# A change to a kernel

A Trainium2 kernel in raw Bass. Each change is traced through the code before it is run; then its result is given, and at the end why.

## The inputs

From the reference program:

~~~python
kernel_name = 'mk_xattn_ffn_d1_seqx_r8_9f8753'
~~~

The reference program's inputs, by name, type and shape:

~~~text
x: float32 [8, 256, 128]
ctx_512: float32 [8, 1601, 64]
L0_xattn_Wq: float32 [128, 128]
L0_xattn_bq: float32 [128]
L0_xattn_Wk: float32 [64, 128]
L0_xattn_bk: float32 [128]
L0_xattn_Wv: float32 [64, 128]
L0_xattn_bv: float32 [128]
L0_ffn_norm_weight: float32 [128]
L0_ffn_router_w: float32 [8, 128]
L0_ffn_sw1: float32 [128, 512]
L0_ffn_sb1: float32 [512]
L0_ffn_sw2: float32 [512, 128]
L0_ffn_sb2: float32 [128]
L0_ffn_ew1: float32 [8, 128, 512]
L0_ffn_eb1: float32 [8, 512]
L0_ffn_ew2: float32 [8, 512, 128]
L0_ffn_eb2: float32 [8, 128]
~~~

## The kernel

This version passes the check below. Parts that the changes do not touch are left out, as marked.

~~~python
from contextlib import ExitStack
import concourse.bass as bass
from concourse import mybir
F32 = mybir.dt.float32
F32R = mybir.dt.float32r
ALU = mybir.AluOpType
ACT = mybir.ActivationFunctionType
AX = mybir.AxisListType.X
P = 128
def wait(eng, sem, value):
    if not (isinstance(value, int) and value <= 0):
        eng.wait_ge(sem, value)
class Chain:
    def __init__(self, eng, sem):
        self.eng, self.sem, self.base, self.n = eng, sem, 0, 0
    def step(self, ins):
        ins.then_inc(self.sem, 1)
        self.n += 1
        self.eng.wait_ge(self.sem, self.base + self.n)
    def enter(self, i, per_round):
        self.first, self.per_round = self.n, per_round
        self.base = (i - 1) * per_round
    def leave(self, rounds):
        assert self.n == self.first + self.per_round, (self.n - self.first, self.per_round)
        self.base, self.n = 0, self.first + rounds * self.per_round
def xattn_moe_kernel(nc, x, ctx, Wq, bq, Wk, bk, Wv, bv, nw, router_w, sw1, sb1, sw2, sb2,
                     ew1, eb1, ew2, eb2, out):
    B, LQ, D = x.shape
    NK, KD = ctx.shape[1:]
    E, _, H = ew1.shape
    T = B * LQ
    NT = T // P
    HB = H // P
    KT = NK // P
    TAIL = NK - KT * P
    TAILE = TAIL + TAIL % 2
    NKT = KT + 1
    NE = E + 1
    CH = 512
    NC = T // CH
    SH = NC * HB
    TOPK = 2
    KJ = TOPK * NT
    SLT = TOPK * T // P + E - 1
    SLW = SLT + SLT % 2
    NCOL = HB + 4
    PAIRS = B // 2
    assert D == P and LQ == 2 * P and 2 * KD == P and T % CH == 0 and B % 2 == 0
    GROUPS = [(a, min(a + 4, NKT)) for a in range(0, NKT, 4)]
    NG = len(GROUPS)
    def tile_rows(j):
        return P if j < KT else TAIL
    xt = x.rearrange("b (s p) d -> p (b s) d", p=P)
    ot = out.rearrange("b (s p) d -> p (b s) d", p=P)
    yn_d = nc.dram_tensor("normed_scratch", (T + 1, D), F32, kind="Internal").ap()
    eo_d = nc.dram_tensor("expert_out_scratch", (TOPK * T + SLT * P, D), F32, kind="Internal").ap()
    with ExitStack() as st:
        def sb(name, shape, dt=F32, ctx_=None):
            return (ctx_ or st).enter_context(nc.sbuf_tensor(name, shape, dt))
        def sem(name):
            return st.enter_context(nc.semaphore(name))
# ... lines 62 to 64 left out
        W = sb("W", [P, 2, NE, 2 * H], F32R)
        Wh, Wl = W[:, 0], W[:, 1]
        ident = sb("ident", [P, P])
        cols = sb("cols", [P, NCOL])
        B1, BQ, BK, NW, SB2 = 0, HB, HB + 1, HB + 2, HB + 3
        sharedT = sb("sharedT", [P, T])
# ... lines 71 to 114 left out
        pr = sb("pr", [P, NT, E])
# ... lines 116 to 122 left out
        both = sb("both", [P, NT, E], F32R)
        first = sb("first", [P, NT, E])
        PAD = NT // 2
        sums = [sb(f"sums{i}", [P, PAD + NT, E]) for i in range(4)]
        before = sb("before", [P, NT, E], F32R)
        msum = sb("msum", [P, E], F32R)
        cw = [sb(f"cw{i}", [P, NT, E]) for i in range(3)]
        wts = sb("wts", [P, TOPK, NT])
        den = sb("den", [P, NT])
# ... lines 132 to 142 left out
        upper = [sb("upper", [P, P]), sb("upperR", [P, P], F32R)]
        ones = [sb("ones", [P, P]), sb("onesR", [P, P], F32R)]
        io1 = sb("io1", [P, P])
        io128 = sb("io128", [P, SLW])
        iden = sb("iden", [P, KJ])
        junk = sb("junk", [P, SLW])
        ixg = sb("ixg", [P, SLW], mybir.dt.uint32)
        ixs = sb("ixs", [P, SLW], mybir.dt.uint32)
        SLG = (SLT + 6) // 4
        epad = sb("epad", [1, SLG + 1, 4])
        eights = sb("eights", [1, 6])
        epack = [sb("epack", [1, SLG, 4]), sb("epack2", [1, SLG, 2]), sb("epack3", [1, 2, SLG])]
        expert_of = sb("expert_of", [1, SLG], mybir.dt.int32)
        row_in = [sb(f"row_in{i}", [P, 1], mybir.dt.uint32) for i in range(2)]
        row_out = [sb(f"row_out{i}", [P, 1], mybir.dt.uint32) for i in range(2)]
        xg = [sb(f"xg{i}", [P, D]) for i in range(2)]
        txh = [sb(f"txh{i}", [P, P], F32R) for i in range(2)]
        txl = [sb(f"txl{i}", [P, P], F32R) for i in range(2)]
        ylo = [sb(f"ylo{i}", [P, D]) for i in range(2)]
        ysb = [sb(f"ysb{i}", [P, D]) for i in range(2)]
        b1B = sb("b1B", [P, E, H])
        b2raw = sb("b2raw", [1, E, D])
        b2r = sb("b2r", [1, E, 2, D], F32R)
        ph2 = ExitStack()
        hot_lo = sb("hot_lo", [P, KJ, P], F32R, ph2)
        hot = sb("hot", [P, KJ, SLW], F32, ph2)
        hot_id = sb("hot_id", [P, KJ, SLW], F32R, ph2)
        ph2.close()
        eo = sb("eo", [P, TOPK, NT, D])
        ps = st.enter_context(nc.psum_tensor("ps", [P, 8, 512], F32))
        S = ps[:, 0:4, :].rearrange("p a b -> p (a b)")
        PT = [ps[:, 4, :], ps[:, 5, :]]
        PV = ps[0:KD, 6, 0:LQ]
        MI = ps[:, 7, :]
        x_in0, x_in1, setup_in = sem("x_in0"), sem("x_in1"), sem("setup_in")
        ctx_in = [sem("ctx_in0"), sem("ctx_in1")]
        cpv_in = [sem("cpv_in0"), sem("cpv_in1")]
        w_in = [sem("w_in0"), sem("w_in1")]
# ... lines 181 to 188 left out
        ln1, ln2 = sem("ln1"), sem("ln2")
        cT_full, cT_out = sem("cT_full"), sem("cT_out")
        xnT_full, xnT_out = sem("xnT_full"), sem("xnT_out")
        q_full, qh_out, q_out = sem("q_full"), sem("qh_out"), sem("q_out")
        s_done = sem("s_done")
        bias_done = sem("bias_done")
        exp_done = sem("exp_done")
        pt_full = sem("pt_full")
        pt0_out, pt1_out = sem("pt0_out"), sem("pt1_out")
        pv_done, oT_out = sem("pv_done"), sem("oT_out")
        o_done, x1_out = sem("o_done"), sem("x1_out")
        yT_full, yTh_out, yT_out = sem("yT_full"), sem("yTh_out"), sem("yT_out")
        lg_full = sem("lg_full")
        xb_out, bqk_out, rinv_out = sem("xb_out"), sem("bqk_out"), sem("rinv_out")
        nexp, sel_out, pos_full, slots_out = sem("nexp"), sem("sel_out"), sem("pos_full"), sem("slots_out")
        b2_hi = sem("b2_hi")
        hot_out, hot_id_out, inv_full, tables = sem("hot_out"), sem("hot_id_out"), sem("inv_full"), sem("tables")
        equal_out, ties_out = sem("equal_out"), sem("ties_out")
        iotas, iotas_r = sem("iotas"), sem("iotas_r")
        yn_st, bias_in, eo_in = sem("yn_st"), sem("bias_in"), [sem(f"eo_in{c}") for c in range(4)]
        up_done, relu_out, split_out = sem("up_done"), sem("relu_out"), sem("split_out")
        down_done = sem("down_done")
        shared_out, sT_full = sem("shared_out"), sem("sT_full")
        rows_out = sem("rows_out")
        gathered, scattered = [sem("gathered0"), sem("gathered1")], [sem("scattered0"), sem("scattered1")]
        tx_full, txh_out, txl_out, tup_full, tup_out = sem("tx_full"), sem("txh_out"), sem("txl_out"), sem("tup_full"), sem("tup_out")
        th_full, thh_out, thl_out, td_full, ty_half, ty_out = sem("th_full"), sem("thh_out"), sem("thl_out"), sem("td_full"), sem("ty_half"), sem("ty_out")
        wts_out, weighed0, weighed1 = sem("wts_out"), sem("weighed0"), sem("weighed1")
        comb_out, out_st = sem("comb_out"), sem("out_st")
        def there(i):
            return not isinstance(i, int) or 0 <= i < SLT
        def experts(eng, h):
            v = eng.value_load(expert_of[0:1, bass.ts(h, 1)], min_val=0, max_val=8 ** 6 - 1)
            return {f: eng.snap((v // 8 ** (f + 2)) % 8 if f > -2 else v % 8, min_val=0, max_val=E - 1) for f in range(-2, 4)}
        def slot_tiles(eng, cycle, load=True):
            def four(h):
                e = experts(eng, h) if load else {}
                for n in range(4):
                    cycle(4 * h + n, n % 2, {-2: e.get(n - 2), 0: e.get(n)}, 2 * h + n // 2)
            four(0)
            with eng.Fori(1, SLT // 4) as h:
                four(h)
            for h in range(SLT // 4, (SLT + 6) // 4):
                four(h)
        PROJECT_AT, ROUTER_AT, YT_AT, LOGITS_AT, TIES_AT, COUNTS_AT, SLOTS_AT = 0, 1, 1, 2, 4, 8, 11
        block = st.enter_context(nc.Block())
        @block.sync
        def _(sp):
            def load_keys(dst, b, done):
                nc.sync.dma_start(dst[:, 0:KT, :], ctx[b, 0:KT * P, :].rearrange("(p j) d -> p j d", j=KT)).then_inc(done, 16)
                nc.sync.dma_start(dst[0:TAIL, KT, :], ctx[b, KT * P:NK, :]).then_inc(done, 16)
            def load_weights(w1, w2, u):
                nc.sync.dma_start(wraw[u][:, 0:H], w1).then_inc(w_in[u], 16)
                nc.sync.dma_start(wraw[u][:, H:2 * H].rearrange("p (j o) -> p j o", j=HB),
                                  w2.rearrange("(j p) o -> p j o", p=P)).then_inc(w_in[u], 16)
            nc.sync.dma_start(xa[:, 0:4, :], xt[:, 0:4, :]).then_inc(x_in0, 16)
            sp.wait_ge(consts, 1)
            load_keys(craw[0], 0, ctx_in[0])
            nc.sync.dma_start(wq_s[:], Wq).then_inc(setup_in, 16)
            nc.sync.dma_start(wk_s[:], Wk).then_inc(setup_in, 16)
            nc.sync.dma_start(rows[0:HB, :], sb1.rearrange("(j p) -> j p", p=P)).then_inc(setup_in, 16)
            for r, v in ((BQ, bq), (BK, bk), (NW, nw), (SB2, sb2)):
                nc.sync.dma_start(rows[r:r + 1, :], v.rearrange("(a p) -> a p", a=1)).then_inc(setup_in, 16)
            nc.sync.dma_start(rw_s[:], router_w).then_inc(setup_in, 16)
            nc.sync.dma_start(wv_s[:], Wv).then_inc(setup_in, 16)
            nc.sync.dma_start(bvB[:], bv.partition_broadcast(P)).then_inc(setup_in, 16)
            nc.sync.dma_start(yn_d[T:T + 1, :], zrow[:]).then_inc(bias_in, 16)
            load_keys(craw[1], 1, ctx_in[1])
            nc.sync.dma_start(xa[:, 4:NT, :], xt[:, 4:NT, :]).then_inc(x_in1, 16)
            load_weights(sw1, sw2, 0)
            load_weights(ew1[0], ew2[0], 1)
            load_keys(cpv[0], 0, cpv_in[0])
            load_keys(cpv[1], 1, cpv_in[1])
            def store_normed(b):
                sp.wait_ge(ln2, b + 1)
                nc.sync.dma_start(yn_d[bass.ts(b, LQ), :].rearrange("(s p) d -> p s d", p=P), yn[:]).then_inc(yn_st, 16)
            def batch(b, u, last):
                if not last:
                    wait(sp, c_split, b + 1)
                    load_keys(craw[u], b + 2, ctx_in[u])
                if not (isinstance(b, int) and b < 2):
                    store_normed(b - 2)
                if not (last and u == 1):
                    wait(sp, w_split, b + 1)
                    load_weights(ew1[b + 1], ew2[b + 1], u)
                if not (isinstance(b, int) and (b == 0 or b == B - 1)):
                    wait(sp, pv_done, b)
                    load_keys(cpv[1 - u], b + 1, cpv_in[1 - u])
            batch(0, 0, False)
            batch(1, 1, False)
            with sp.Fori(1, PAIRS - 1) as i:
                batch(2 * i, 0, False)
                batch(2 * i + 1, 1, False)
            batch(B - 2, 0, True)
            batch(B - 1, 1, True)
            store_normed(B - 2)
            store_normed(B - 1)
            sp.wait_ge(x1_out, B)
            nc.sync.dma_start(b1B[:], eb1.partition_broadcast(P)).then_inc(bias_in, 16)
            nc.sync.dma_start(b2raw[:], eb2.rearrange("(a e) d -> a e d", a=1)).then_inc(bias_in, 16)
            sp.wait_ge(scattered[0], 16 * ((SLT + 1) // 2))
            sp.wait_ge(scattered[1], 16 * (SLT // 2))
            for c in range(4):
                for k in range(TOPK):
                    t = slice(c * NT // 4, (c + 1) * NT // 4)
                    nc.sync.dma_start(eo[:, k, t, :], eo_d[k * T:(k + 1) * T, :].rearrange(
                        "(t p) d -> p t d", p=P)[:, t, :]).then_inc(eo_in[c], 16)
            for c in range(4):
                t = slice(c * NT // 4, (c + 1) * NT // 4)
                sp.wait_ge(comb_out, c + 1)
                nc.sync.dma_start(ot[:, t, :], xa[:, t, :]).then_inc(out_st, 16)
            sp.wait_ge(out_st, 16 * 4)
        @block.gpsimd
        def _(pool):
            ch = Chain(pool, pool_chain)
# ... lines 304 to 306 left out
            gp.memset(craw[1][:, KT, :], 0.0).then_inc(consts, 1)
            ch.step(gp.memset(ident[:], 0.0))
            gp.affine_select(out=ident[:], in_=ident[:], compare_op=ALU.not_equal, fill=1.0, base=0,
                             pattern=[[-1, P]], channel_multiplier=1).then_inc(consts, 1)
            gp.memset(eps1[:], 1e-5)
            gp.memset(eps2[:], 1e-8)
            ch.step(gp.memset(mhalf[:], -0.5))
            def split_ctx(b, k):
                pool.wait_ge(c_hi, b + 1)
                gp.tensor_tensor(cnat[:, :, KD:2 * KD], craw[k][:], cnat[:, :, 0:KD].bitcast(F32),
                                 ALU.subtract).then_inc(c_split, 1)
            def split_weights(n, e, u):
                pool.wait_ge(w_hi, n + 1)
                gp.tensor_tensor(Wl[:, e, :], wraw[u][:], Wh[:, e, :].bitcast(F32), ALU.subtract).then_inc(w_split, 1)
            def norm1(b):
                wait(pool, xnT_full, b)
                t = bass.ts(b, 2)
                ch.step(gp.tensor_tensor(xn[:], xa[:, t, :], mv1[:, t, 0:1].broadcast_to([P, 2, D]), ALU.subtract))
                gp.tensor_tensor(xn[:], xn[:], rstd1[:, 1, t].unsqueeze(2).broadcast_to([P, 2, D]),
                                 ALU.mult).then_inc(ln1, 1)
                gp.tensor_tensor(xa[:, t, :], xa[:, t, :],
                                 bvB[:].unsqueeze(1).broadcast_to([P, 2, D]), ALU.add).then_inc(xb_out, 1)
            def norm2(b):
                pool.wait_ge(stats2_out, b + 1)
# ... lines 331 to 341 left out
                gp.tensor_tensor(yn[:], yn[:], lnt[:, 0, :].unsqueeze(2).broadcast_to([P, 2, D]),
                                 ALU.mult).then_inc(ln2, 1)
            def rstd(t):
                ch.step(gp.tensor_tensor(rstd1[:, 0, t], mv1[:, t, 1], eps1[:, t], ALU.add))
                ch.step(gp.tensor_tensor(rstd1[:, 1, t], rstd1[:, 0, t], mhalf[:, t], ALU.pow))
# ... lines 347 to 355 left out
            def cycle(b, k):
                if not (isinstance(b, int) and b >= B - 2):
                    norm1(b + 2)
                if not (isinstance(b, int) and b < 2):
                    norm2(b - 2)
                split_weights(b, E if isinstance(b, int) and b == 0 else b - 1, k)
                if not (isinstance(b, int) and b >= B - 2):
                    split_ctx(b + 2, k)
# ... lines 364 to 391 left out
            gp.iota(junk[:], pattern=[[P, SLW]], base=TOPK * T + 1, channel_multiplier=1,
                    allow_small_or_imprecise_dtypes=True).then_inc(iotas, 1)
            pool.wait_ge(split_out, LOGITS_AT)
            for n in range(LOGITS_AT, SH):
                if n == TIES_AT:
                    pool.wait_ge(equal_out, 1)
                    gp.tensor_tensor(rk[0][:], rk[0][:], lowi[:].unsqueeze(1).broadcast_to([P, NT, E, E]),
                                     ALU.mult).then_inc(ties_out, 1)
                if n == SLOTS_AT:
                    pool.wait_ge(hot_out, 1)
                    gp.tensor_tensor(hot_id[:], hot[:], iden[:].unsqueeze(2).broadcast_to([P, KJ, SLW]),
                                     ALU.mult).then_inc(hot_id_out, 1)
                pool.wait_ge(relu_out, n + 1)
                gp.tensor_tensor(hl[n % HB][:], rl[n % 2][:], hh[n % HB][:].bitcast(F32),
                                 ALU.subtract).then_inc(split_out, 1)
            def gather(q):
                gp.indirect_dma_start(xg[q][:], None, yn_d, bass.IndirectOffsetOnAxis(row_in[q][:], 0)).then_inc(gathered[q], 16)
            def scatter(q):
                gp.indirect_dma_start(eo_d, bass.IndirectOffsetOnAxis(row_out[q][:], 0), ysb[q][:], None).then_inc(scattered[q], 16)
            def cycle(i, q, e, h):
                if there(i + 2):
                    pool.wait_ge(rows_out, i + 3)
                    gp.nop(nofuse=True)
                    gather(q)
                if there(i - 3):
                    pool.wait_ge(ty_out, i - 2)
                    gp.nop(nofuse=True)
                    scatter(1 - q)
            pool.wait_ge(yn_st, 16 * B)
            pool.wait_ge(bias_in, 16 * 3)
            pool.wait_ge(rows_out, 2)
            gather(0)
            gather(1)
            slot_tiles(pool, cycle, load=False)
            pool.wait_ge(wts_out, 1)
            for c in range(4):
                pool.wait_ge(eo_in[c], 32)
                t = slice(c * NT // 4, (c + 1) * NT // 4)
                gp.tensor_tensor(eo[:, 1, t, :], eo[:, 1, t, :],
                                 wts[:, 1, t].unsqueeze(2).broadcast_to([P, NT // 4, D]), ALU.mult).then_inc(weighed1, 1)
        @block.scalar
        def _(act):
            a = nc.scalar
            act.wait_ge(setT, 4)
            a.copy(wqT[:], ps[:, 0, 0:D]).then_inc(setT_out, 1)
            a.copy(cols[:], ps[:, 2, 0:NCOL]).then_inc(setT_out, 1)
            a.copy(rwT[:], ps[:, 3, 0:E]).then_inc(setT_out, 1)
            act.wait_ge(setM, 3)
            a.copy(wqk[:], ps[:, 0, 0:2 * KD + 1]).then_inc(setM_out, 1)
            def ctx_groups(b, k, gs):
                for g in gs:
                    j0, j1 = GROUPS[g]
                    act.wait_ge(cT_full, NG * b + g + 1)
                    w = (j1 - j0) * P if j1 <= KT else TAILE
                    a.copy(cT[k][:, j0 * P:j0 * P + w], PT[g % 2][:, 0:w]).then_inc(cT_out, 1)
            def queriesT(b):
                act.wait_ge(xnT_full, b + 1)
                a.copy(xnT[:], MI[:, 0:LQ]).then_inc(xnT_out, 1)
            def queries(b, k):
                act.wait_ge(q_full, b + 1)
                a.activation(qh[k][:], MI[:, 0:LQ], ACT.Identity, bias=bqk[:, 0:1]).then_inc(qh_out, 1)
            def ctx_hi(b, k):
                wait(act, ctx_in[k], (b + (2 - k)) * 16)
                wait(act, cT_full, NG * b)
                a.copy(cnat[:, :, 0:KD], craw[k][:]).then_inc(c_hi, 1)
            def weights_hi(n, e, u):
                wait(act, w_in[u], (n + (2 - u)) * 16)
                a.copy(Wh[:, e, :], wraw[u][:]).then_inc(w_hi, 1)
            def exps(g, k, s):
                act.wait_ge(bias_done, g + 1)
                a.activation(probs[s][:, 0:1024], S[:, 0:1024], ACT.Exp, bias=nbias[s][:],
                             accum_out=rsum[k][:, s, 0:1]).then_inc(exp_done, 1)
                a.activation(probs[s][:, 1024:NK], S[:, 1024:NK], ACT.Exp, bias=nbias[s][:],
                             accum_out=rsum[k][:, s, 1:2]).then_inc(exp_done, 1)
            def prob_groups(b, k, ns):
                for n in ns:
                    j0, j1 = GROUPS[n]
                    act.wait_ge(pt_full, NG * (2 * b + 1) + n + 1)
                    r = tile_rows(j1 - 1)
                    a.copy(pT[k][0:r, j0:j1, P:2 * P],
                           PT[n % 2][0:r, 0:(j1 - j0) * P].rearrange("p (a b) -> p a b", b=P)).then_inc(pt1_out, 1)
            def attn_out(b):
                act.wait_ge(pv_done, b + 1)
                a.copy(oT[:], PV).then_inc(oT_out, 1)
            def normedT(b):
                act.wait_ge(yT_full, b + 1)
                a.activation(xTh[:, bass.ts(b, LQ)], MI[:, 0:LQ], ACT.Copy, scale=cols[:, NW:NW + 1]).then_inc(yTh_out, 1)
            ctx_hi(0, 0)
            ctx_groups(0, 0, range(NG))
            ctx_hi(1, 1)
            act.wait_ge(bqk_out, 1)
            queriesT(0)
            queries(0, 0)
# ... lines 485 to 521 left out
            def relu_shared(n):
                j, bias = n % HB, cols[:, B1 + n % HB:B1 + n % HB + 1]
                act.wait_ge(up_done, n + 1)
                wait(act, down_done, n - 3)
                a.activation(hh[j][:], ps[:, j, :], ACT.Relu, bias=bias)
                wait(act, split_out, n - 1)
                a.activation(rl[n % 2][:], ps[:, j, :], ACT.Relu, bias=bias).then_inc(relu_out, 1)
            def shared(c):
                act.wait_ge(down_done, HB * (c + 1))
                a.activation(sharedT[:, c * CH:(c + 1) * CH], ps[:, 4 + c % 2, :], ACT.Identity,
                             bias=cols[:, SB2:SB2 + 1]).then_inc(shared_out, 1)
            for n in range(SH):
                relu_shared(n)
# ... lines 535 to 538 left out
                if n == LOGITS_AT:
                    act.wait_ge(lg_full, 1)
                    a.activation(pr[:].rearrange("p t e -> p (t e)"), ps[:, 6, 384:384 + NT * E], ACT.Exp,
                                 scale=-1.0).then_inc(nexp, 1)
            shared(NC - 1)
            def cycle(i, q, e, h):
                if there(i + 1):
                    tile_x(i + 1, 1 - q)
                if there(i - 2):
                    act.wait_ge(td_full, i - 1)
                    a.copy(ylo[q][:], ps[:, 5 + q, D:2 * D]).then_inc(ty_half, 1)
                if there(i):
                    act.wait_ge(th_full, i + 1)
                    a.activation(hh[q][:], ps[:, 3 + q, :], ACT.Relu).then_inc(thh_out, 1)
            def tile_x(i, q):
                act.wait_ge(tx_full, i + 1)
                wait(act, tup_full, i - 1)
                a.activation(txh[q][:], ps[:, 7 * q, 0:P], ACT.Copy, scale=cols[:, NW:NW + 1]).then_inc(txh_out, 1)
            tile_x(0, 0)
            slot_tiles(act, cycle, load=False)
            act.wait_ge(wts_out, 1)
            for c in range(4):
                act.wait_ge(eo_in[c], 32)
                for t in range(c * NT // 4, (c + 1) * NT // 4):
                    last = a.activation(eo[:, 0, t, :], eo[:, 0, t, :], ACT.Copy, scale=wts[:, 0, t:t + 1])
                last.then_inc(weighed0, 1)
        @block.tensor
        def _(pe):
            mm, tr = nc.tensor.matmul, nc.tensor.transpose
            pe.wait_ge(consts, 2)
            pe.wait_ge(setup_in, 16 * 10)
            tr(ps[:, 0, 0:D], wq_s[:], ident[:]).then_inc(setT, 1)
            tr(ps[:, 1, 0:KD], wk_s[:], ident[0:KD, 0:KD]).then_inc(setT, 1)
            tr(ps[:, 2, 0:NCOL], rows[:], ident[0:NCOL, 0:NCOL]).then_inc(setT, 1)
            tr(ps[:, 3, 0:E], rw_s[:], ident[0:E, 0:E]).then_inc(setT, 1)
            pe.wait_ge(setT_out, 6)
            mm(ps[:, 0, 0:2 * KD + 1], wqT[:], wk2T[:], start=True, stop=True).then_inc(setM, 1)
            mm(ps[:, 1, 0:1], wk2T[:, 0:2 * KD], cols[:, BQ:BQ + 1], start=True, stop=True).then_inc(setM, 1)
            mm(ps[:, 2, 0:1], bqrep[:], cols[:, BK:BK + 1], start=True, stop=True).then_inc(setM, 1)
            def ctx_groups(b, gs):
                for g in gs:
# ... lines 580 to 593 left out
            def queriesT(b):
                pe.wait_ge(ln1, b + 1)
                wait(pe, x1_out, b - 3)
                wait(pe, q_out, b)
                for s in range(2):
                    last = tr(MI[:, s * P:(s + 1) * P], xn[:, s, :], ident[:])
                last.then_inc(xnT_full, 1)
            def queries(b):
                pe.wait_ge(xnT_out, b + 1)
                mm(MI[:, 0:LQ], wqk[:, 0:2 * KD], xnT[:], start=True, stop=True)
                for s in range(2):
                    last = mm(MI[:, LQ + s:LQ + s + 1], xnT[:, s * P:(s + 1) * P], wqk[:, 2 * KD:2 * KD + 1],
                              start=True, stop=True)
                last.then_inc(q_full, 1)
# ... lines 608 to 638 left out
            def attend(b, k, j0, j1):
                if j0 == 0:
                    pe.wait_ge(pt0_out, NG * (b + 1))
                    pe.wait_ge(pt1_out, NG * (b + 1))
                    pe.wait_ge(cpv_in[k], (b + 2 - k) * 16)
                    wait(pe, oT_out, b)
                for j in range(j0, j1):
                    r = tile_rows(j)
                    last = mm(PV, cpv[k][0:r, j, :], pT[k][0:r, j, :], start=(j == 0), stop=(j == NKT - 1))
                if j1 == NKT:
                    last.then_inc(pv_done, 1)
            def project(b):
                pe.wait_ge(oT_out, b + 1)
                wait(pe, yT_out, b)
                pe.wait_ge(q_out, min(b + 4, B) if isinstance(b, int) else b + 4)
                for s in range(2):
                    last = mm(MI[:, s * P:(s + 1) * P], oT[:, s * P:(s + 1) * P], wv_s[:], start=True, stop=True)
                last.then_inc(o_done, 1)
            def normedT(b, queries_read, projections_read):
                pe.wait_ge(ln2, b + 1)
                pe.wait_ge(q_out, queries_read)
                pe.wait_ge(x1_out, projections_read)
                wait(pe, yT_out, b)
                for s in range(2):
                    last = tr(MI[:, s * P:(s + 1) * P], yn[:, s, :], ident[:])
                last.then_inc(yT_full, 1)
            def router(t0, t1):
                for t in range(t0, t1):
                    lg, x_t = ps[:, 6, 384 + t * E:384 + (t + 1) * E], slice(t * P, (t + 1) * P)
                    mm(lg, xTh[:, x_t], rwTh[:], start=True, stop=False)
                    mm(lg, xTl[:, x_t], rwTh[:], start=False, stop=False)
                    last = mm(lg, xTh[:, x_t], rwTl[:], start=False, stop=True)
                return last
# ... lines 672 to 684 left out
                def attend_before(j0, j1):
                    if not first:
                        attend(b - 1, 1 - k, j0, j1)
# ... lines 688 to 721 left out
            LAG = 3
            def up(n, e, j, xs):
                wait(pe, relu_out, n - 3)
                w = slice(j * P, (j + 1) * P)
                mm(ps[:, j, :], Wh[:, e, w], xTh[:, xs], start=True, stop=False)
                mm(ps[:, j, :], Wh[:, e, w], xTl[:, xs], start=False, stop=False)
                mm(ps[:, j, :], Wl[:, e, w], xTh[:, xs], start=False, stop=True).then_inc(up_done, 1)
            def down(n, e, j, y):
                pe.wait_ge(split_out, n + 1)
                w = slice(H + j * P, H + (j + 1) * P)
                mm(ps[:, y, :], Wh[:, e, w], hh[j][:], start=(j == 0), stop=False)
                mm(ps[:, y, :], Wl[:, e, w], hh[j][:], start=False, stop=False)
                last = mm(ps[:, y, :], Wh[:, e, w], hl[j][:], start=False, stop=(j == HB - 1))
                last.then_inc(down_done, 1)
            def down_shared(n):
                c = n // HB
                if n % HB == 0:
                    wait(pe, shared_out, c - 1)
                down(n, E, n % HB, 4 + c % 2)
            pos, cnt, invp = ps[:, 6, 0:NT * E], ps[:, 6, NT * E:NT * E + E], ps[:, 6, 256:256 + SLW]
            def counts():
                pe.wait_ge(iotas_r, 1)
                pe.wait_ge(sel_out, 1)
                flat = both[:].rearrange("p t e -> p (t e)")
                mm(pos, upper[1][:], flat, start=True, stop=False)
                mm(pos, ones[1][:], before[:].rearrange("p t e -> p (t e)"), start=False, stop=True)
                mm(cnt, ones[1][:], msum[:], start=True, stop=True).then_inc(pos_full, 1)
            def invert():
                pe.wait_ge(hot_id_out, 1)
                for half in range(2):
                    pe.wait_ge(slots_out, half + 1)
                    for j in range(half * KJ // 2, (half + 1) * KJ // 2):
                        last = mm(invp, hot_lo[:, j, :], hot_id[:, j, :], start=(j == 0), stop=(j == KJ - 1))
                last.then_inc(inv_full, 1)
            pe.wait_ge(w_split, NE)
            for n in range(SH):
                up(n, E, n % HB, slice(n // HB * CH, (n // HB + 1) * CH))
                if n >= LAG:
                    down_shared(n - LAG)
                if n == PROJECT_AT:
                    project(B - 1)
                if n == ROUTER_AT:
                    pe.wait_ge(yT_out, B - 1)
                    router(0, NT - 2)
                if n == YT_AT:
                    normedT(B - 1, B, B)
                if n == LOGITS_AT:
                    pe.wait_ge(yT_out, B)
                    router(NT - 2, NT).then_inc(lg_full, 1)
                if n == COUNTS_AT:
                    counts()
            for n in range(SH - LAG, SH):
                down_shared(n)
            invert()
            pe.wait_ge(tables, 1)
            def tile_xT(i, q, n):
                pe.wait_ge(gathered[q], 16 * n)
                wait(pe, txl_out, i - 1)
                tr(ps[:, 7 * q, 0:P], xg[q][:], ident[:]).then_inc(tx_full, 1)
            def cycle(i, q, e, h):
                if there(i):
                    pe.wait_ge(txl_out, i + 1)
                    wait(pe, tup_out, i - 1)
                    y = ps[:, 1 + q, :]
                    mm(y, txh[q][:], W[:, 0, e[0], 0:H], start=True, stop=False)
                    mm(y, txl[q][:], W[:, 0, e[0], 0:H], start=False, stop=False)
                    mm(y, txh[q][:], W[:, 1, e[0], 0:H], start=False, stop=True).then_inc(tup_full, 1)
                if there(i + 1):
                    tile_xT(i + 1, 1 - q, h + 1 + q)
                if there(i - 2):
                    pe.wait_ge(thl_out, i - 1)
                    wait(pe, ty_out, i - 3)
                    mm(ps[:, 5 + q, 0:2 * D], ones[1][0:1, :], b2r[0:1, e[-2], :, :].rearrange("a k d -> a (k d)"),
                       start=True, stop=False)
                    for j in range(HB):
                        w, k = slice(H + j * P, H + (j + 1) * P), slice(j * P, (j + 1) * P)
                        mm(ps[:, 5 + q, 0:2 * D].rearrange("p (a d) -> p a d", a=2), hh[q][:, k], W[:, :, e[-2], w],
                           start=False, stop=False)
                        last = mm(ps[:, 5 + q, 0:D], hl[q][:, k], W[:, 0, e[-2], w], start=False, stop=(j == HB - 1))
                    last.then_inc(td_full, 1)
                if there(i):
                    pe.wait_ge(tup_out, i + 1)
                    wait(pe, thl_out, i - 1)
                    for j in range(HB):
                        last = tr(ps[:, 3 + q, j * P:(j + 1) * P], rl[q][:, j * P:(j + 1) * P], ident[:])
                    last.then_inc(th_full, 1)
            tile_xT(0, 0, 1)
            slot_tiles(pe, cycle)
            pe.wait_ge(ty_out, SLT)
            for c in range(NC):
                for t in range(CH // P):
                    last = tr(ps[:, c, t * P:(t + 1) * P], sharedT[:, c * CH + t * P:c * CH + (t + 1) * P], ident[:])
                last.then_inc(sT_full, 1)
        @block.vector
        def _(dve):
            v = nc.vector
            ch = Chain(dve, dve_chain)
            def stats2(b):
                for s in range(2):
                    last = v.bn_stats(st6b[:, s, :], xa[:, 2 * b + s, :])
                return last
            def moments2():
                for s in range(2):
                    last = v.bn_aggr(mv2[:, s, :], st6b[:, s, :])
                last.then_inc(stats2_out, 1)
            def stats(t0, t1):
                for t in range(t0, t1):
                    last = v.bn_stats(st6[:, t, :], xa[:, t, :])
                ch.step(last)
                for t in range(t0, t1):
                    last = v.bn_aggr(mv1[:, t, :], st6[:, t, :])
                last.then_inc(stats1, 1)
# ... lines 834 to 839 left out
            v.tensor_copy(wk2T[:, 2 * KD:2 * KD + 1], cols[:, BK:BK + 1]).then_inc(setT_out, 1)
            v.tensor_copy(bqrep[:], cols[:, BQ:BQ + 1].broadcast_to([P, P])).then_inc(setT_out, 1)
            ch.step(v.tensor_copy(rwTh[:], rwT[:]))
            ch.step(v.tensor_tensor(rwTl[:], rwT[:], rwTh[:].bitcast(F32), ALU.subtract))
# ... lines 844 to 847 left out
            def queries(b, k):
                dve.wait_ge(qh_out, b + 1)
                v.scalar_tensor_tensor(out=ql[k][:], in0=MI[:, 0:LQ], scalar=bqk[:, 0:1], in1=qh[k][:].bitcast(F32),
                                       op0=ALU.add, op1=ALU.subtract)
                v.tensor_scalar(cq[k][:], MI[:, LQ:LQ + 2], bqk[:, 1:2], None, ALU.add).then_inc(q_out, 1)
            def row_max(g, k, s):
                dve.wait_ge(s_done, 2 * g + 1)
                v.tensor_reduce(mx[:, 0:1], S[:, 0:1024], AX, ALU.max)
                dve.wait_ge(s_done, 2 * g + 2)
                ch.step(v.tensor_reduce(mx[:, 1:2], S[:, 1024:NK], AX, ALU.max))
                ch.step(v.scalar_tensor_tensor(out=mx[:, 2:3], in0=mx[:, 0:1], scalar=mx[:, 1:2],
                                               in1=cq[k][:, s:s + 1], op0=ALU.max, op1=ALU.add))
                v.scalar_tensor_tensor(out=nbias[s][:], in0=mx[:, 2:3], scalar=-1.0, in1=cq[k][:, s:s + 1],
                                       op0=ALU.mult, op1=ALU.add).then_inc(bias_done, 1)
            def prob_groups(b, k, ns):
                for n in ns:
                    j0, j1 = GROUPS[n]
                    dve.wait_ge(pt_full, NG * 2 * b + n + 1)
                    r = tile_rows(j1 - 1)
                    v.tensor_copy(pT[k][0:r, j0:j1, 0:P],
                                  PT[n % 2][0:r, 0:(j1 - j0) * P].rearrange("p (a b) -> p a b", b=P)).then_inc(pt0_out, 1)
            def row_sums(b, k):
                dve.wait_ge(exp_done, 4 * b + 4)
                ch.step(v.tensor_tensor(rinv[:, 0, :], rsum[k][:, :, 0], rsum[k][:, :, 1], ALU.add))
                v.reciprocal(rinv[:, 1, :], rinv[:, 0, :]).then_inc(rinv_out, 1)
            def x1(b):
                dve.wait_ge(rinv_out, b + 1)
                dve.wait_ge(xb_out, b + 1)
                dve.wait_ge(o_done, b + 1)
                for s in range(2):
                    last = v.scalar_tensor_tensor(out=xa[:, 2 * b + s, :], in0=MI[:, s * P:(s + 1) * P],
                                                  scalar=rinv[:, 1, s:s + 1], in1=xa[:, 2 * b + s, :],
                                                  op0=ALU.mult, op1=ALU.add)
                last.then_inc(x1_out, 1)
                dve.wait_ge(x1_out, b + 1)
            def normedT(b):
                dve.wait_ge(yTh_out, b + 1)
                t = bass.ts(b, LQ)
                v.scalar_tensor_tensor(out=xTl[:, t], in0=MI[:, 0:LQ], scalar=cols[:, NW:NW + 1],
                                       in1=xTh[:, t].bitcast(F32), op0=ALU.mult, op1=ALU.subtract).then_inc(yT_out, 1)
            queries(0, 0)
            row_max(0, 0, 0)
# ... lines 890 to 923 left out
            def last_x1(b):
                x1(b)
                if b == B - 2:
                    row_sums(B - 1, 1)
                ch.step(stats2(b))
                dve.wait_ge(ln2, b)
                moments2()
            def split_shared(n):
                dve.wait_ge(relu_out, n + 1)
                v.tensor_tensor(hl[n % HB][:], rl[n % 2][:], hh[n % HB][:].bitcast(F32),
                                ALU.subtract).then_inc(split_out, 1)
            last_x1(B - 2)
            normedT(B - 2)
# ... lines 937 to 945 left out
            v.tensor_tensor(rk[0][:], pr[:].unsqueeze(2).broadcast_to([P, NT, E, E]),
                            pr[:].unsqueeze(3).broadcast_to([P, NT, E, E]), ALU.is_equal).then_inc(equal_out, 1)
            ch.step(v.tensor_tensor(rk[1][:], pr[:].unsqueeze(2).broadcast_to([P, NT, E, E]),
                                    pr[:].unsqueeze(3).broadcast_to([P, NT, E, E]), ALU.is_gt))
# ... lines 950 to 953 left out
            v.tensor_copy(upper[1][:], upper[0][:])
            v.tensor_copy(ones[1][:], ones[0][:]).then_inc(iotas_r, 1)
            v.tensor_scalar(first[:], rank[:], 0.5, None, ALU.is_lt)
            v.tensor_scalar(both[:], rank[:], 1.5, None, ALU.is_lt)
            ch.step(v.tensor_scalar(sums[0][:, PAD:], rank[:], 1.5, None, ALU.is_lt))
            def shifted(i, t):
                return sums[i][:, PAD - t:PAD - t + NT]
# ... lines 961 to 981 left out
            ch.step(v.tensor_copy(sloti[:, 0], slot[:]))
            ch.step(v.tensor_scalar(sloti[:, 1], sloti[:, 0], P - 1, None, ALU.bitwise_and))
            ch.step(v.tensor_copy(slo[:], sloti[:, 1]))
            ch.step(v.tensor_tensor(shi[:], slot[:], slo[:], ALU.subtract))
            slo_, shi_ = slo[:].rearrange("p k t -> p (k t)"), shi[:].rearrange("p k t -> p (k t)")
            dve.wait_ge(yn_st, 16 * B)
            v.tensor_tensor(hot[:], io128[:].unsqueeze(1).broadcast_to([P, KJ, SLW]),
                            shi_.unsqueeze(2).broadcast_to([P, KJ, SLW]), ALU.is_equal).then_inc(hot_out, 1)
            for half in range(2):
                j = slice(half * KJ // 2, (half + 1) * KJ // 2)
                v.tensor_tensor(hot_lo[:, j, :], io1[:].unsqueeze(1).broadcast_to([P, KJ // 2, P]),
                                slo_[:, j].unsqueeze(2).broadcast_to([P, KJ // 2, P]), ALU.is_equal).then_inc(slots_out, 1)
            ch.step(v.tensor_tensor(cmpT[:], io128[0:1, 0:SLT].unsqueeze(2).broadcast_to([1, SLT, E]),
                                    off[0:1, 1, :].unsqueeze(1).broadcast_to([1, SLT, E]), ALU.is_ge))
            ch.step(v.tensor_reduce(texp[:], cmpT[:], AX, ALU.add))
            ch.step(v.tensor_scalar(epad[:].rearrange("a g f -> a (g f)")[:, 2:2 + SLT], texp[:], float(E - 1), None, ALU.min))
            v.tensor_tensor(epack[0][:], epad[:, 0:SLG, :], eights[:, 0:4].unsqueeze(1).broadcast_to([1, SLG, 4]), ALU.mult)
            ch.step(v.tensor_tensor(epack[1][:], epad[:, 1:SLG + 1, 0:2], eights[:, 4:6].unsqueeze(1).broadcast_to([1, SLG, 2]), ALU.mult))
            v.tensor_reduce(epack[2][:, 0, :], epack[0][:], AX, ALU.add)
            ch.step(v.tensor_reduce(epack[2][:, 1, :], epack[1][:], AX, ALU.add))
            v.tensor_tensor(expert_of[:], epack[2][:, 0, :], epack[2][:, 1, :], ALU.add)
            dve.wait_ge(bias_in, 16 * 3)
            v.tensor_copy(b2r[:, :, 0, :], b2raw[:]).then_inc(b2_hi, 1)
            dve.wait_ge(b2_hi, 1)
            v.tensor_tensor(b2r[:, :, 1, :], b2raw[:], b2r[:, :, 0, :].bitcast(F32), ALU.subtract)
            dve.wait_ge(inv_full, 1)
            v.tensor_scalar(inv[0][:], invp, 0.5, None, ALU.is_lt)
            ch.step(v.tensor_scalar(inv[1][:], invp, T + 0.5, float(-T), ALU.is_gt, ALU.mult))
            v.scalar_tensor_tensor(out=inv[2][:], in0=inv[0][:], scalar=T + 1.0, in1=invp, op0=ALU.mult, op1=ALU.add)
            ch.step(v.tensor_tensor(inv[3][:], inv[0][:], junk[:], ALU.mult))
            v.tensor_tensor(inv[2][:], inv[2][:], inv[1][:], ALU.add)
            ch.step(v.tensor_tensor(inv[4][:], inv[3][:], invp, ALU.add))
            v.tensor_scalar(ixg[:], inv[2][:], -1.0, None, ALU.add)
            v.tensor_scalar(ixs[:], inv[4][:], -1.0, None, ALU.add).then_inc(tables, 1)
            def tile_x(i, q):
                dve.wait_ge(txh_out, i + 1)
                v.scalar_tensor_tensor(out=txl[q][:], in0=ps[:, 7 * q, 0:P], scalar=cols[:, NW:NW + 1],
                                       in1=txh[q][:].bitcast(F32), op0=ALU.mult, op1=ALU.subtract).then_inc(txl_out, 1)
            def cycle(i, q, e, h):
                if there(i):
# ... lines 1022 to 1027 left out
                if there(i - 1):
                    dve.wait_ge(thh_out, i)
                    v.scalar_tensor_tensor(out=hl[1 - q][:], in0=ps[:, 4 - q, :], scalar=0.0,
                                           in1=hh[1 - q][:].bitcast(F32), op0=ALU.max, op1=ALU.subtract).then_inc(thl_out, 1)
                if there(i - 2):
                    dve.wait_ge(ty_half, i - 1)
                    wait(dve, scattered[q], 16 * (h - 1))
                    v.tensor_copy(row_out[q][:], ixs[:, bass.ts(i - 2, 1)])
                    v.tensor_tensor(ysb[q][:], ps[:, 5 + q, 0:D], ylo[q][:], ALU.add).then_inc(ty_out, 1)
            def rows_in(i, q):
                v.tensor_copy(row_in[q][:], ixg[:, bass.ts(i, 1)]).then_inc(rows_out, 1)
            dve.wait_ge(tables, 1)
            rows_in(0, 0)
            rows_in(1, 1)
            tile_x(0, 0)
            rows_in(2, 0)
            slot_tiles(dve, cycle)
            ch.step(v.tensor_tensor(cw[0][:], first[:], pr[:], ALU.mult))
            ch.step(v.tensor_tensor(cw[1][:], both[:].bitcast(F32), pr[:], ALU.mult))
            v.tensor_reduce(wts[:, 0, :], cw[0][:], AX, ALU.add)
            ch.step(v.tensor_tensor(cw[2][:], cw[1][:], cw[0][:], ALU.subtract))
            ch.step(v.tensor_reduce(wts[:, 1, :], cw[2][:], AX, ALU.add))
            ch.step(v.tensor_tensor(den[:], wts[:, 0, :], wts[:, 1, :], ALU.add))
            ch.step(v.tensor_scalar(den[:], den[:], 1e-6, None, ALU.add))
            ch.step(v.reciprocal(den[:], den[:]))
            v.tensor_tensor(wts[:], wts[:], den[:].unsqueeze(1).broadcast_to([P, TOPK, NT]), ALU.mult).then_inc(wts_out, 1)
            def add_shared(c):
                dve.wait_ge(sT_full, c + 1)
                t = slice(c * (CH // P), (c + 1) * (CH // P))
                ch.step(v.tensor_tensor(xa[:, t, :], ps[:, c, :].rearrange("p (t d) -> p t d", d=D), xa[:, t, :], ALU.add))
            for c in range(NC):
                add_shared(c)
            for c in range(4):
                t = slice(c * NT // 4, (c + 1) * NT // 4)
                for k, weighed in enumerate((weighed0, weighed1)):
                    dve.wait_ge(weighed, c + 1)
                    last = v.tensor_tensor(xa[:, t, :], xa[:, t, :], eo[:, k, t, :], ALU.add)
                    if k == 0:
                        ch.step(last)
                last.then_inc(comb_out, 1)
_INS = ['x', 'ctx_512', 'L0_xattn_Wq', 'L0_xattn_bq', 'L0_xattn_Wk', 'L0_xattn_bk', 'L0_xattn_Wv', 'L0_xattn_bv',
        'L0_ffn_norm_weight', 'L0_ffn_router_w', 'L0_ffn_sw1', 'L0_ffn_sb1', 'L0_ffn_sw2', 'L0_ffn_sb2',
        'L0_ffn_ew1', 'L0_ffn_eb1', 'L0_ffn_ew2', 'L0_ffn_eb2']
_OUTS = [((8, 256, 128), 'float32')]
def kernel(**inputs):
# ... lines 1073 to 1078 left out
    for name in _INS:
        a = _np.ascontiguousarray(inputs[name])
        arrays[f"in_{name}_dram"] = a
        args.append(nc.dram_tensor(f"in_{name}_dram", a.shape, _mybir.dt.from_np(a.dtype), kind="ExternalInput").ap())
    for i, (shape, dtype) in enumerate(_OUTS):
        dt = _mybir.dt.from_np(_np.dtype(dtype))
        args.append(nc.dram_tensor(f"out_{i}_dram", shape, dt, kind="ExternalOutput").ap())
# ... lines 1086 to 1090 left out
~~~

## The check

Each version is built for the chip and then run in the instruction-level simulator with its race detector on. The run must end, and the outputs must be finite and agree with the reference within bounds. A version can fail by a data race, a semaphore race, a deadlock, NaN or inf, wrong values, a read of memory that it has not written, or a refusal by the build. The simulator fills memory that was never written with NaN and refuses most reads of bytes that still belong to an earlier tile. The race detector takes semaphore waits and drains, with what follows from them, as order. Queue order serves between TensorE's matmuls and transposes, except in the row-tile case below; on another engine it does not order a compute instruction's write after an earlier compute instruction's read, whatever the distance. It also counts as data races, when nothing orders them, two engines on one PSUM bank and 32-partition quadrant, reads included; two matmuls from different row tiles of one tiling mode into one bank and quadrant; and two Pool instructions in which different Q7 cores both read or both write the same 16 partitions, the cores being counted from each operand's start partition. A wait on an engine's compute instruction covers its earlier compute instructions. Most reads of SBUF or PSUM bytes last written under another tensor's name are refused, padding included.

## Change 1, to the kernel above

~~~diff
--- before.py
+++ after.py
@@ -161,8 +161,8 @@
         ylo = [sb(f"ylo{i}", [P, D]) for i in range(2)]
         ysb = [sb(f"ysb{i}", [P, D]) for i in range(2)]
         b1B = sb("b1B", [P, E, H])
-        b2raw = sb("b2raw", [1, E, D])
-        b2r = sb("b2r", [1, E, 2, D], F32R)
+        b2s = sb("b2s", [E, D])
+        combT = sb("combT", [E, T])
         ph2 = ExitStack()
         hot_lo = sb("hot_lo", [P, KJ, P], F32R, ph2)
         hot = sb("hot", [P, KJ, SLW], F32, ph2)
@@ -201,7 +201,6 @@
         lg_full = sem("lg_full")
         xb_out, bqk_out, rinv_out = sem("xb_out"), sem("bqk_out"), sem("rinv_out")
         nexp, sel_out, pos_full, slots_out = sem("nexp"), sem("sel_out"), sem("pos_full"), sem("slots_out")
-        b2_hi = sem("b2_hi")
         hot_out, hot_id_out, inv_full, tables = sem("hot_out"), sem("hot_id_out"), sem("inv_full"), sem("tables")
         equal_out, ties_out = sem("equal_out"), sem("ties_out")
         iotas, iotas_r = sem("iotas"), sem("iotas_r")
@@ -213,6 +212,7 @@
         gathered, scattered = [sem("gathered0"), sem("gathered1")], [sem("scattered0"), sem("scattered1")]
         tx_full, txh_out, txl_out, tup_full, tup_out = sem("tx_full"), sem("txh_out"), sem("txl_out"), sem("tup_full"), sem("tup_out")
         th_full, thh_out, thl_out, td_full, ty_half, ty_out = sem("th_full"), sem("thh_out"), sem("thl_out"), sem("td_full"), sem("ty_half"), sem("ty_out")
+        combT_full, combT_out = sem("combT_full"), sem("combT_out")
         wts_out, weighed0, weighed1 = sem("wts_out"), sem("weighed0"), sem("weighed1")
         comb_out, out_st = sem("comb_out"), sem("out_st")
         def there(i):
@@ -285,7 +285,7 @@
             store_normed(B - 1)
             sp.wait_ge(x1_out, B)
             nc.sync.dma_start(b1B[:], eb1.partition_broadcast(P)).then_inc(bias_in, 16)
-            nc.sync.dma_start(b2raw[:], eb2.rearrange("(a e) d -> a e d", a=1)).then_inc(bias_in, 16)
+            nc.sync.dma_start(b2s[:], eb2).then_inc(bias_in, 16)
             sp.wait_ge(scattered[0], 16 * ((SLT + 1) // 2))
             sp.wait_ge(scattered[1], 16 * (SLT // 2))
             for c in range(4):
@@ -554,6 +554,9 @@
                 act.wait_ge(tx_full, i + 1)
                 wait(act, tup_full, i - 1)
                 a.activation(txh[q][:], ps[:, 7 * q, 0:P], ACT.Copy, scale=cols[:, NW:NW + 1]).then_inc(txh_out, 1)
+            for c in range(NC):
+                act.wait_ge(combT_full, c + 1)
+                a.copy(combT[:, c * CH:(c + 1) * CH], ps[0:E, 1 + c, :]).then_inc(combT_out, 1)
             tile_x(0, 0)
             slot_tiles(act, cycle, load=False)
             act.wait_ge(wts_out, 1)
@@ -773,6 +776,13 @@
             for n in range(SH - LAG, SH):
                 down_shared(n)
             invert()
+            pe.wait_ge(wts_out, 1)
+            pe.wait_ge(shared_out, NC)
+            for c in range(NC):
+                for t in range(CH // P):
+                    last = tr(ps[0:E, 1 + c, t * P:(t + 1) * P], cw[0][:, c * CH // P + t, :], ident[:])
+                last.then_inc(combT_full, 1)
+            pe.wait_ge(combT_out, NC)
             pe.wait_ge(tables, 1)
             def tile_xT(i, q, n):
                 pe.wait_ge(gathered[q], 16 * n)
@@ -791,12 +801,10 @@
                 if there(i - 2):
                     pe.wait_ge(thl_out, i - 1)
                     wait(pe, ty_out, i - 3)
-                    mm(ps[:, 5 + q, 0:2 * D], ones[1][0:1, :], b2r[0:1, e[-2], :, :].rearrange("a k d -> a (k d)"),
-                       start=True, stop=False)
                     for j in range(HB):
                         w, k = slice(H + j * P, H + (j + 1) * P), slice(j * P, (j + 1) * P)
                         mm(ps[:, 5 + q, 0:2 * D].rearrange("p (a d) -> p a d", a=2), hh[q][:, k], W[:, :, e[-2], w],
-                           start=False, stop=False)
+                           start=(j == 0), stop=False)
                         last = mm(ps[:, 5 + q, 0:D], hl[q][:, k], W[:, 0, e[-2], w], start=False, stop=(j == HB - 1))
                     last.then_inc(td_full, 1)
                 if there(i):
@@ -807,10 +815,13 @@
                     last.then_inc(th_full, 1)
             tile_xT(0, 0, 1)
             slot_tiles(pe, cycle)
+            pe.wait_ge(bias_in, 16 * 3)
             pe.wait_ge(ty_out, SLT)
             for c in range(NC):
                 for t in range(CH // P):
-                    last = tr(ps[:, c, t * P:(t + 1) * P], sharedT[:, c * CH + t * P:c * CH + (t + 1) * P], ident[:])
+                    y, x_t = ps[:, c, t * P:(t + 1) * P], slice(c * CH + t * P, c * CH + (t + 1) * P)
+                    mm(y, combT[:, x_t], b2s[:], start=True, stop=False)
+                    last = mm(y, sharedT[:, x_t], ident[:], start=False, stop=True)
                 last.then_inc(sT_full, 1)
         @block.vector
         def _(dve):
@@ -1000,10 +1011,19 @@
             v.tensor_reduce(epack[2][:, 0, :], epack[0][:], AX, ALU.add)
             ch.step(v.tensor_reduce(epack[2][:, 1, :], epack[1][:], AX, ALU.add))
             v.tensor_tensor(expert_of[:], epack[2][:, 0, :], epack[2][:, 1, :], ALU.add)
-            dve.wait_ge(bias_in, 16 * 3)
-            v.tensor_copy(b2r[:, :, 0, :], b2raw[:]).then_inc(b2_hi, 1)
-            dve.wait_ge(b2_hi, 1)
-            v.tensor_tensor(b2r[:, :, 1, :], b2raw[:], b2r[:, :, 0, :].bitcast(F32), ALU.subtract)
+            ch.step(v.tensor_tensor(cw[0][:], first[:], pr[:], ALU.mult))
+            ch.step(v.tensor_tensor(cw[1][:], both[:].bitcast(F32), pr[:], ALU.mult))
+            v.tensor_reduce(wts[:, 0, :], cw[0][:], AX, ALU.add)
+            ch.step(v.tensor_tensor(cw[2][:], cw[1][:], cw[0][:], ALU.subtract))
+            ch.step(v.tensor_reduce(wts[:, 1, :], cw[2][:], AX, ALU.add))
+            ch.step(v.tensor_tensor(den[:], wts[:, 0, :], wts[:, 1, :], ALU.add))
+            ch.step(v.tensor_scalar(den[:], den[:], 1e-6, None, ALU.add))
+            ch.step(v.reciprocal(den[:], den[:]))
+            ch.step(v.tensor_tensor(wts[:], wts[:], den[:].unsqueeze(1).broadcast_to([P, TOPK, NT]), ALU.mult))
+            ch.step(v.tensor_tensor(cw[2][:], both[:].bitcast(F32), first[:], ALU.subtract))
+            v.tensor_tensor(cw[1][:], first[:], wts[:, 0, :].unsqueeze(2).broadcast_to([P, NT, E]), ALU.mult)
+            ch.step(v.tensor_tensor(cw[2][:], cw[2][:], wts[:, 1, :].unsqueeze(2).broadcast_to([P, NT, E]), ALU.mult))
+            v.tensor_tensor(cw[0][:], cw[1][:], cw[2][:], ALU.add).then_inc(wts_out, 1)
             dve.wait_ge(inv_full, 1)
             v.tensor_scalar(inv[0][:], invp, 0.5, None, ALU.is_lt)
             ch.step(v.tensor_scalar(inv[1][:], invp, T + 0.5, float(-T), ALU.is_gt, ALU.mult))
@@ -1042,15 +1062,6 @@
             tile_x(0, 0)
             rows_in(2, 0)
             slot_tiles(dve, cycle)
-            ch.step(v.tensor_tensor(cw[0][:], first[:], pr[:], ALU.mult))
-            ch.step(v.tensor_tensor(cw[1][:], both[:].bitcast(F32), pr[:], ALU.mult))
-            v.tensor_reduce(wts[:, 0, :], cw[0][:], AX, ALU.add)
-            ch.step(v.tensor_tensor(cw[2][:], cw[1][:], cw[0][:], ALU.subtract))
-            ch.step(v.tensor_reduce(wts[:, 1, :], cw[2][:], AX, ALU.add))
-            ch.step(v.tensor_tensor(den[:], wts[:, 0, :], wts[:, 1, :], ALU.add))
-            ch.step(v.tensor_scalar(den[:], den[:], 1e-6, None, ALU.add))
-            ch.step(v.reciprocal(den[:], den[:]))
-            v.tensor_tensor(wts[:], wts[:], den[:].unsqueeze(1).broadcast_to([P, TOPK, NT]), ALU.mult).then_inc(wts_out, 1)
             def add_shared(c):
                 dve.wait_ge(sT_full, c + 1)
                 t = slice(c * (CH // P), (c + 1) * (CH // P))
~~~

### Trace

1. The diff in order.
 - SBUF: `b2raw`, `b2r` go; `b2s` [E, D] and `combT` [E, T] come, both F32.
 - Semaphores: `b2_hi` goes, `combT_full` and `combT_out` come.
 - SP: the third `bias_in` DMA now fills `b2s`.
 - ACT: four copies from `ps[0:E, 1 + c, :]` into `combT`, before `tile_x(0, 0)`.
 - PE: after `invert()`, transposes of `cw[0]` into banks 1 to 4, with waits on `wts_out`, `shared_out`, `combT_out`.
 - PE cycle: the bias matmul goes; the first `hh` matmul takes `start=(j == 0)`.
 - PE tail: a `bias_in` wait, and two matmuls per tile instead of a transpose.
 - DVE: the `bias_in` wait and `b2r` lines go; the weights move ahead of the `inv_full` wait and `cw[0]` becomes a combined table.

2. Sizes. T = 8 * 256 = 2048, so NT = 16, NC = 4, KJ = 32. The expert packing uses base 8; E = 8 is taken. Per partition the old pair took 4096 + 8192 = 12288 bytes, the new pair 512 + 8192 = 8704. Space shrinks by 3584 bytes, and later tensors slide down.

3. Could the slide place a tensor over bytes still in use? Some earlier allocations are not printed. `b2s` starts where `b2raw` did and lies inside its range; its DMA still follows `sp.wait_ge(x1_out, B)`. It now writes partitions 0 to 7 rather than only 0, yet the attention reads of any such bytes precede the last `x1`. `combT` lies inside the old pair's range and is written after `wts_out`, later still. `hot_lo` and `hot` are written after `dve.wait_ge(yn_st, 16 * B)` and after `pos_full`; what they now cover was covered by tensors under similar waits. `eo` still starts at `hot_lo` and is loaded after the scatters. The printed lines show no conflict.

4. DVE weights chain, line by line. `cw[0]`, then `cw[1]`, each stepped. The reduce into `wts[:, 0, :]` is not stepped, but the following stepped `cw[2]` subtract covers it. `wts[:, 1, :]`, `den` three times, then `wts` in place are stepped. Next `cw[2] = both - first`: its earlier reader, the second reduce, was stepped. `cw[1]` is overwritten unstepped; its reader, the earlier subtract, was stepped. The `cw[2]` multiply is stepped and its wait covers `cw[1]`. The last add overwrites `cw[0]`, whose readers finished long before. No read-after-write or write-after-read is left open.
 Operands: `first`, `both`, `pr` are unchanged by any later printed line; `both` is bitcast to F32. The broadcasts of `wts` are [P, 16, 8]. `then_inc(wts_out, 1)` fires once, and the old increment is removed, so all waits for 1 have one source.

5. Do the added chain steps upset a later count? `Chain.enter` records `self.first = self.n` and bases on the round, so any starting n serves. DVE cycle lines are partly left out, but nothing there depends on the absolute count as printed.

6. The removed `dve.wait_ge(bias_in, 16 * 3)` also guarded `b1B`, presumably read in the omitted lines of DVE's cycle. Is `b1B` landed by then? Pool has `pool.wait_ge(bias_in, 16 * 3)` before `gather(0)`. PE waits `gathered[0]` 16 before `tx_full`; ACT waits `tx_full` before `txh_out`; DVE's `tile_x(0, 0)` waits `txh_out` 1. So every cycle read on DVE follows the full 48 by a chain of waits. The three DMAs (`zrow`, `b1B`, `b2s`) give exactly 48, and no partial value is waited on.

7. Deadlock over the new PE waits. `wts_out` needs DVE, whose preceding waits are `pos_full` from `counts()` at n = 8 and `yn_st`; none needs PE work after `invert()`. DVE then waits `inv_full`, already issued by `invert()`. `shared_out` 4 needs ACT's `shared(3)`, which needs `down_done` 16, issued before `invert()`. ACT waits `combT_full` c + 1 only after `shared(3)`; PE raises it without awaiting ACT between chunks. `combT_out` reaches 4. No cycle forms.

8. PSUM in the transposes. Chunk 0 uses bank 1, chunk 1 bank 2, chunk 3 bank 4. Earlier readers: relu reads of banks 0 to 3 and shared reads of 4 and 5 on ACT, all before `shared_out` 4. While ACT copies bank 1 + c, PE writes bank 2 + c. DVE reads `invp` in bank 6. PE's next writes, `tile_xT(0)` in bank 0 and `tup` in 1 and 2, follow `combT_out` 4. No bank is shared by two engines at once.

9. Shapes. `cw[0][:, 4c + t, :]` is [128, 8]; the output `ps[0:8, ..]` is [8, 128] and the identity [128, 128] matches the input's partitions. `c * CH // P` gives 0, 4, 8, 12. All fp32. Four 128-column writes fill the 512 columns before each copy, so `combT` is fully written. Clearing bits per transpose does no harm, as nothing accumulates there.

10. Expert down projection. For j = 0 the `hh` matmul over 0:2D starts the group, covering both the high and low halves; `hl` then adds into 0:D with `start=False`, and j = 1 to 3 accumulate. Stale data cannot enter: the PSUM page of the Trainium skill says a first matmul overwrites its own outputs and clears the bank's bits. `ylo` reads D:2D, which is written. `wait(pe, ty_out, i - 3)` still precedes the write.

11. Tail. For each 128-column y: `combT` [8, 128] against `b2s` [8, 128], start; then `sharedT` [128, 128] against `ident`, accumulating. The next tile's start clears the bank's bits, but the previous tile's group is complete and its data stays. Row extents differ (8 then 128). Are these different row tiles of one mode? The short one sits at row 0 and the full one spans the array, so they are not two row tiles of one mode; both also run in queue order on PE. `b2s` is ordered by the new `bias_in` wait, `combT` by `combT_out`, `sharedT` by `shared_out`. Banks 0 to 3 were last read by ACT and DVE before `ty_out` SLT.

12. Values. Previously each slot row carried b2[e] and was scaled by its weight. Now the row lacks it, and the tail adds sum over e of (first*w0 + second*w1)*b2[e] per token, with normalised weights. Token order: `combT` column 128*(4c + t) + p matches `sharedT`'s. The sum is the same, in full fp32.

13. Remaining references. `b2raw`, `b2r`, `b2_hi` appear in no other printed line; `ones[1]` is still used by `counts()`. `expert_of` is still covered by `tables`.

14. Weighing. The riskiest change is the loss of DVE's `bias_in` wait over `b1B`; Pool's wait ahead of `gather(0)` closes it through `gathered`, `tx_full`, `txh_out`. Next is bank 4's new transpose, closed by `pe.wait_ge(shared_out, NC)`. What remains is doubt over unseen allocations. The forecast is a pass.

Verdict before the run: it passes the check (chance of passing: 88 in 100).

### Result

The version passed the check.

## Why change 1 passed

A near version failed with a data race:

~~~text
PsumBankConflict: PSUM bank conflict (core 0): PE WRITE(ps) and the earlier Activation READ(ps) both use PSUM bank 4, partitions 0-31, and nothing orders them: the earlier instruction is Activation instruction #185 and engine PE is only synchronized with Activation instructions through #184.
Prior Instruction I-1158 : ACT Activation wait:S[down_done]>=12 out=[dt.float32@sharedT_set+1024:[[2048, 128], [1, 512]]] in=[dt.float32@ps_set+2048:[[4096, 128], [1, 512]], dt.float32@cols_set+7:[[8, 128], [1, 1]], 1, 0] func=ActivationFunctionType.Identity  update:S[shared_out]++1
[cut]
~~~

From that version to this one:

~~~diff
--- before.py
+++ after.py
@@ -778,4 +778,5 @@
             invert()
             pe.wait_ge(wts_out, 1)
+            pe.wait_ge(shared_out, NC)
             for c in range(NC):
                 for t in range(CH // P):
@@ -820,6 +821,6 @@
                 for t in range(CH // P):
                     y, x_t = ps[:, c, t * P:(t + 1) * P], slice(c * CH + t * P, c * CH + (t + 1) * P)
-                    tr(y, sharedT[:, x_t], ident[:])
-                    last = mm(y, combT[:, x_t], b2s[:], start=False, stop=True)
+                    mm(y, combT[:, x_t], b2s[:], start=True, stop=False)
+                    last = mm(y, sharedT[:, x_t], ident[:], start=False, stop=True)
                 last.then_inc(sT_full, 1)
         @block.vector
~~~

The place most easily broken is PSUM bank 4. The new transposes write `ps[0:E, 1 + c, t * P:(t + 1) * P]`, so c = 3 lands in bank 4, while ACT's `shared(c)` reads `ps[:, 4 + c % 2, :]`. Its reads for c = 0 and c = 2 use that bank.

The added `pe.wait_ge(shared_out, NC)` keeps it right: `shared_out` rises once per chunk, so 4 means that all four reads are finished. `invert()` and `pe.wait_ge(wts_out, 1)` do not give that order, since neither depends on the last shared reads.

The near version lacks that wait. It also differs in the tail, where a transpose comes first and the `combT` matmul adds to it; those lines write only `ps[:, c, ...]`, banks 0 to 3, so they are not the bank 4 fault. Its message names the Activation read with `S[down_done]>=12` and output `sharedT_set+1024`. That is chunk 2, because HB * 3 = 12 and 2 * 512 = 1024, against a PE write to bank 4, partitions 0-31. The PE instruction itself is not printed; it is likely the c = 3 transpose into `ps[0:E, 4, ...]`.

The deciding rule is that two engines on one bank and quadrant need an order. It comes from the message and from the Trainium skill's PSUM page, which reports a collision error for a TensorE write against a ScalarE read.

In the older kernel the bias matmul used `ps[:, 5 + q, ...]`, and no write to bank 4 stood at this point. The next one, `th_full`'s transposes, followed a chain through ACT's tile work, which ACT does after `shared(NC - 1)`.

The trace in hindsight. The forecast was right. Step 8 decided it: it put chunk 3 in bank 4, named the shared reads there and relied on `shared_out` 4; step 7 showed that the wait can be met. The recount agrees: 16 `down_done` for the last chunk, 12288 against 8704 bytes, 48 on `bias_in`, offsets 0, 4, 8, 12. Step 14 ranked `b1B` above bank 4; the near run shows bank 4 to be a real hazard. Step 6 guessed that `b1B` is read in left-out lines of DVE's cycle, and step 3 rested partly on unprinted allocations and attention reads; step 7 named `pos_full` as a DVE wait from left-out lines. The pass settles these doubts for the simulator's check only; nothing was run on a chip.

To carry over. When matmuls or transposes are added at a point where a PSUM bank used to be idle, list for every loop trip which other engine last read that bank, and find the semaphore wait that covers the final such read. Waits for the new operand's data need not cover it.
